# A change to a kernel

A Trainium2 kernel in raw Bass. Each change is traced through the code before it is run; then its result is given, and at the end why.

## The inputs

From the reference program:

~~~python
kernel_name = 'mk_pixart_seq_d4_seqx_r4_d05e4d'
~~~

The reference program's inputs, by name, type and shape:

~~~text
x: float32 [2, 1024, 256]
ctx_1024: float32 [2, 64, 256]
cond_1024: float32 [2, 256]
L0_xcond_Wq: float32 [256, 256]
L0_xcond_bq: float32 [256]
L0_xcond_Wkv: float32 [256, 512]
L0_xcond_bkv: float32 [512]
L0_xcond_Wp: float32 [256, 256]
L0_xcond_bp: float32 [256]
L0_xcond_Wss_q: float32 [256, 512]
L0_xcond_bss_q: float32 [512]
L0_xcond_Wss_kv: float32 [256, 512]
L0_xcond_bss_kv: float32 [512]
L1_xcond_ln_gamma: float32 [256]
L1_xcond_ln_beta: float32 [256]
L1_xcond_Wq: float32 [256, 256]
L1_xcond_Wk: float32 [256, 256]
L1_xcond_Wv: float32 [256, 256]
L1_xcond_router_W: float32 [768, 3]
L1_xcond_router_b: float32 [3]
L1_xcond_e_w1: float32 [3, 768, 512]
L1_xcond_e_b1: float32 [3, 512]
L1_xcond_e_w2: float32 [3, 512, 256]
L1_xcond_e_b2: float32 [3, 256]
L1_xcond_gate_w1: float32 [768, 256]
L1_xcond_gate_b1: float32 [256]
L1_xcond_gate_w2: float32 [256, 256]
L1_xcond_gate_b2: float32 [256]
L1_xcond_out_w: float32 [256, 256]
L1_xcond_out_b: float32 [256]
L2_xcond_W_mod: float32 [256, 1536]
L2_xcond_b_mod: float32 [1536]
L2_xcond_W_qkv: float32 [256, 768]
L2_xcond_b_qkv: float32 [768]
L2_xcond_W_proj: float32 [256, 256]
L2_xcond_b_proj: float32 [256]
L2_xcond_W_qc: float32 [256, 256]
L2_xcond_b_qc: float32 [256]
L2_xcond_W_kvc: float32 [256, 512]
L2_xcond_b_kvc: float32 [512]
L2_xcond_W_cproj: float32 [256, 256]
L2_xcond_b_cproj: float32 [256]
L2_xcond_W_mlp1: float32 [256, 1024]
L2_xcond_b_mlp1: float32 [1024]
L2_xcond_W_mlp2: float32 [1024, 256]
L2_xcond_b_mlp2: float32 [256]
L3_xcond_w_ada: float32 [256, 2304]
L3_xcond_b_ada: float32 [2304]
L3_xcond_w_qkv: float32 [256, 768]
L3_xcond_b_qkv: float32 [768]
L3_xcond_w_so: float32 [256, 256]
L3_xcond_b_so: float32 [256]
L3_xcond_w_q: float32 [256, 256]
L3_xcond_b_q: float32 [256]
L3_xcond_w_kv: float32 [256, 512]
L3_xcond_b_kv: float32 [512]
L3_xcond_w_co: float32 [256, 256]
L3_xcond_b_co: float32 [256]
L3_xcond_w_m1: float32 [256, 2048]
L3_xcond_b_m1: float32 [2048]
L3_xcond_w_m2: float32 [1024, 256]
L3_xcond_b_m2: float32 [256]
~~~

## The kernel

This version passes the check below. Parts that the changes do not touch are left out, as marked.

~~~python
from contextlib import ExitStack
import numpy as np
import concourse.bass as bass
import concourse.mybir as mybir
F32 = mybir.dt.float32
F32R = mybir.dt.float32r
ALU = mybir.AluOpType
ACT = mybir.ActivationFunctionType
X = mybir.AxisListType.X
P = 128
D = 256
KC = D // P
B = 2
L = 1024
T = L // P
NB = 2
TB = T // NB
BLK = TB * P
# ... lines 19 to 21 left out
S = 64
SHIFT = 64
E = 3
RH = 512
MC = E * RH // P
# ... lines 27 to 31 left out
L1_SCALE = float(D) ** -0.5
# ... lines 33 to 57 left out
def build(nc, out, g):
    es = ExitStack()
    with es:
        base = (nc.sbuf_base + 63) // 64 * 64
        top = [base]
        def at(name, shape, dt, offset):
            return nc.alloc_sbuf_tensor_at(name, shape, dt, offset=offset)
        def keep(name, shape, dt=F32):
            size = int(np.prod(shape[1:])) * 4
            o = top[0]
            top[0] = o + (size + 31) // 32 * 32
            return at(name, shape, dt, o)
        def region(size):
            o = top[0]
            top[0] += size
            return o
        def sem(name):
            return es.enter_context(nc.semaphore(name))
        ident = keep("ident", [P, P])
        head_mask = keep("head_mask", [P, HC])
        ones_ctx = keep("ones_ctx", [P, 32])
        ones_win = keep("ones_win", [P, 2, 32])
        sel = keep("sel", [P, 4, 4, P], F32R)
        k_aug = keep("k_aug", [P, 1])
        minus_half = keep("minus_half", [P, TB])
        sel3 = keep("sel3", [E, E, P])
        b2 = keep("b2", [E, D])
        vb2 = keep("vb2", [P, D])
        vb3 = keep("vb3", [P, D])
        rb = keep("rb", [P, E])
        colT = keep("colT", [P, N_COL])
        mod2 = keep("mod2", [P, B, N_MC])
        kT2 = keep("kT2", [P, 3, KC, B, S])
# ... lines 91 to 97 stand in the diff
        kw = keep("kw", [P, KC, S + E])
        kT = keep("kT", [P, 3, KC, S])
        rc = keep("rc", [P, E])
# ... lines 101 to 106 stand in the diff
        rstd = keep("rstd", [P, NB, TB])
        mx = keep("mx", [P, 2, H])
        mm = keep("mm", [P, 2, T])
        mh = keep("mh", [P, 2, T], F32R)
        fr = keep("fr", [P, 2, TB, 4])
        r1m = keep("r1m", [P, NB, TB])
        lg = keep("lg", [P, NB, TB, E])
        rm = keep("rm", [P, NB, TB])
        RA = region(40 * 1024 + 64)
        RC1 = region(34 * 1024)
        RC2 = region(24 * 1024)
        RF = region(48 * 1024)
        assert top[0] <= nc.sbuf_usable_end, (top[0], nc.sbuf_usable_end)
        K1 = 1024
        def weights(start, items):
            made, o = [], start
            for name, shape in items:
                made.append(at(name, shape, F32, o))
                o += (int(np.prod(shape[1:])) * 4 + 31) // 32 * 32
            return made, o
        (wq0, wp0, w1, wg1, w2, wg2, wout, wv2, wqk2), e0 = weights(RA, [
            ("wq0", [P, KC, D]), ("wp0", [P, KC, D]), ("w1", [P, E, KC, RH]), ("wg1", [P, KC, D]),
            ("w2", [P, MC, D]), ("wg2", [P, KC, D]), ("wout", [P, KC, D]),
            ("wv2", [P, KC, D]), ("wqk2", [P, KC, 2 * D])])
        assert e0 <= RC1
        (wproj, wqc, wcp, wm1, wm2, wqkv3, wso, wq3, wco), e1 = weights(RC1, [
            ("wproj", [P, KC, D]), ("wqc", [P, KC, D]), ("wcp", [P, KC, D]), ("wm1", [P, KC, HID]),
            ("wm2", [P, NC_HID, D]), ("wqkv3", [P, KC, 3 * D]), ("wso", [P, KC, D]), ("wq3", [P, KC, D]),
            ("wco", [P, KC, D])])
        assert e1 <= RC2
# ... lines 137 to 151 stand in the diff
        s_mrow = [s_mrow01[:, 0], s_mrow01[:, 1], s_mrow2, s_mrow01[:, 0]]
        xhat = at("xhat", [P, T, D], F32, RF)
        yT = at("yT", [P, NB, KC, BLK], F32, RF)
        qT = at("qT", [P, NB, KC, BLK], F32, RF + 8 * K1)
        oT = at("oT", [P, NB, KC, BLK], F32, RF + 8 * K1)
        ring = at("ring", [P, 4, BLK], F32, RF + 16 * K1)
        kblk = at("kblk", [P, KC, HC, S], F32, RF + 16 * K1)
        rs = at("rs", [P, BLK], F32, RF + 20 * K1)
        m8 = at("m8", [P, 2, H, TOPK], F32, RF + 22 * K1)
        prob = at("prob", [P, 2, 1024], F32, RF + 24 * K1)
        probT = at("probT", [P, 2, HC, P], F32, RF + 32 * K1)
        vx = at("vx", [P, HC, 64], F32, RF + 40 * K1)
# ... lines 164 to 175 stand in the diff
        kx = at("kx", [P, 4, L], F32R, RA + 16 * K1)
        dense = [at(n, [P, L], F32R, o) for n, o in (("q_hi", RC2 + 8 * K1), ("q_lo", RA + 32 * K1),
                                                     ("k_hi", RC2), ("k_lo", RC2 + 4 * K1))]
        v2 = at("v2", [P, T, H * VS + HD], F32, RC2 + 12 * K1)
        pt = at("pt", [P, 8, L], F32, RF + 16 * K1)
        full = [hT[:, qk].rearrange("p c q -> p (c q)") for qk in range(2)]
        accS = at("accS", [P, 2, BLK], F32, RF + 8 * K1)
        mt = at("mt", [P, T, P], F32, RF + 12 * K1)
        w1s = at("w1s", [P, 2, KC, HID], F32R, RA)
        w2s = at("w2s", [P, 2, NC_HID, D], F32R, RA + 16 * K1)
        hs = at("hs", [P, NB, 2, KC, BLK], F32R, RF + 24 * K1)
        gelu = at("gelu", [P, 4, BLK], F32, RA + 32 * K1)
        gelus = [at("gelu_hi", [P, 4, BLK], F32R, RF + 16 * K1), at("gelu_lo", [P, 4, BLK], F32R, RF + 40 * K1)]
        gate3 = [at("gate3_0", [P, 4, BLK], F32, RA), at("gate3_1", [P, 4, BLK], F32, RF + 16 * K1)]
        up3 = [at("up3_0", [P, 4, BLK], F32, RA + 8 * K1), at("up3_1", [P, 4, BLK], F32, RF + 24 * K1)]
        taken = at("taken", [P, 2, H * S], F32, RA + 16 * K1)
        prob3 = at("prob3", [P, 3, H * S], F32, RA + 24 * K1)
        v3 = at("v3", [P, T, H, 32], F32, RA)
        kT3 = at("kT3", [P, NB, KC, BLK], F32, RA + 16 * K1)
        ps = es.enter_context(nc.psum_tensor("ps", [P, 8, 512], F32))
        consts_ld, ident_ld, rows_ld, ctx_ld = sem("consts_ld"), sem("ident_ld"), sem("rows_ld"), sem("ctx_ld")
        s_mod_ld, s_kv_ld, s_l1_ld, rc1_ld = sem("s_mod_ld"), sem("s_kv_ld"), sem("s_l1_ld"), sem("rc1_ld")
        ra_ld, rc2_ld, out_stored = sem("ra_ld"), sem("rc2_ld"), [sem("out_stored0"), sem("out_stored1")]
        x_ld = [sem("x_ld0"), sem("x_ld1")]
        set_pe, set_act, set_dve, set_pool = sem("set_pe"), sem("set_act"), sem("set_dve"), sem("set_pool")
        mrow_done, mrow_copied = sem("mrow_done"), sem("mrow_copied")
        dve_step, ctx_var, ctx_rstd = sem("dve_step"), sem("ctx_var"), sem("ctx_rstd")
        begun = sem("begun")
        ve_ready, rstd_ready, xhat_ready = sem("ve_ready"), sem("rstd_ready"), sem("xhat_ready")
        ln_turned, hT_ready = sem("ln_turned"), sem("hT_ready")
        q_done, qT_ready = sem("q_done"), sem("qT_ready")
        kblk_ready, s_ready, s_read, p_exp, p_turned, pT_ready = (sem(n) for n in (
            "kblk_ready", "s_ready", "s_read", "p_exp", "p_turned", "pT_ready"))
        ts_ready, ts_read, top_marked, top_sub, top_exp, top_ready, tp_turned, tpT_ready, tpv_done, to_ready, to_turned, toT_ready = (sem(n) for n in (
# ... lines 210 to 217 stand in the diff
            "g1_done", "g1_ready", "g2_done", "gT_ready", "pbc_done", "pbc_ready"))
        mt_clear, ot_turned, passed = sem("mt_clear"), sem("ot_turned"), sem("passed")
        h1_done, h1_act, h1_ready, w2_done, rT_ready = (sem(n) for n in (
            "h1_done", "h1_act", "h1_ready", "w2_done", "rT_ready"))
        h2_done, h2_ready, w22_done = sem("h2_done"), sem("h2_ready"), sem("w22_done")
        h3_done, h3_read, h3_ready, w32_done = sem("h3_done"), sem("h3_read"), sem("h3_ready"), sem("w32_done")
        v_done, v_ready, v2_clear = sem("v_done"), sem("v_ready"), sem("v2_clear")
        ring_ready, ring_read, spread_read, hi_ready, lo_ready, full_done, full_ready = (sem(n) for n in (
            "ring_ready", "ring_read", "spread_read", "hi_ready", "lo_ready", "full_done", "full_ready"))
        st_ready, pt_ready, pv2_done, acc_read, mt_ready = (sem(n) for n in (
            "st_ready", "pt_ready", "pv2_done", "acc_read", "mt_ready"))
        w_hi, w_split, hs_lo, h2_lo = sem("w_hi"), sem("w_split"), sem("hs_lo"), sem("h2_lo")
        qk3_done, qk3_ready, v3_done, v3_ready, v3_clear = (sem(n) for n in (
            "qk3_done", "qk3_ready", "v3_done", "v3_ready", "v3_clear"))
        wk_ready, ws_ready, ws_read, wp_exp, wp_turned, wpT_ready, wpv_done, wo_ready = (sem(n) for n in (
            "wk_ready", "ws_ready", "ws_read", "wp_exp", "wp_turned", "wpT_ready", "wpv_done", "wo_ready"))
        block = es.enter_context(nc.Block())
        def rows(a):
# ... lines 236 to 242 left out
        def load_rows(eng, first, last):
            r = 0
            for i, name in enumerate(vectors):
# ... lines 246 to 253 left out
                if first <= i < last:
                    eng.dma_start(s_rows[r:r + n, :], a[0:n * P].rearrange("(n p) -> n p", p=P)).then_inc(rows_ld, 16)
# ... lines 256 to 258 left out
        def _(sp):
            sp.dma_start(s_ctx[:, :], g["ctx_1024"].rearrange("b s d -> (b s) d")).then_inc(ctx_ld, 16)
            sp.dma_start(ident[:, :], g["c_ident"]).then_inc(ident_ld, 16)
            load_rows(sp, 0, len(vectors))
            for tile, name in ((s_q1, "L1_xcond_Wq"), (s_k1, "L1_xcond_Wk"), (s_v1, "L1_xcond_Wv")):
                sp.dma_start(tile[:, :, :], rows(g[name])).then_inc(s_l1_ld, 16)
            for e in range(E):
                sp.dma_start(s_ev[:, e, :, :], rows(g["L1_xcond_e_w1"][e, D:2 * D, :])).then_inc(s_l1_ld, 16)
                sp.dma_start(s_an[:, e, :, :], rows(g["L1_xcond_e_w1"][e, 2 * D:3 * D, :])).then_inc(s_l1_ld, 16)
            for tile, name, part in ((s_gev, "L1_xcond_gate_w1", 1), (s_gan, "L1_xcond_gate_w1", 2),
                                     (s_rev, "L1_xcond_router_W", 1), (s_ran, "L1_xcond_router_W", 2)):
                sp.dma_start(tile[:, :, :], rows(g[name][part * D:(part + 1) * D, :])).then_inc(s_l1_ld, 16)
# ... lines 271 to 276 left out
            for tile, name, a, z in ((vb2, "L2_xcond_b_qkv", 2 * D, 3 * D), (vb3, "L3_xcond_b_qkv", 2 * D, 3 * D),
                                     (rb, "L1_xcond_router_b", 0, E)):
                sp.dma_start(tile[:, :], g[name][a:z].unsqueeze(0).broadcast_to([P, z - a])).then_inc(consts_ld, 16)
            for i, name in enumerate(("L0_xcond_bkv", "L2_xcond_b_kvc", "L3_xcond_b_kv")):
                sp.dma_start(s_vb[:, i, :], g[name][D:2 * D].unsqueeze(0).broadcast_to([P, D])).then_inc(consts_ld, 16)
            sp.dma_start(b2[:, :], g["L1_xcond_e_b2"]).then_inc(consts_ld, 16)
            def load_ra():
                for tile, name in ((wq0, "L0_xcond_Wq"), (wp0, "L0_xcond_Wp"), (wg2, "L1_xcond_gate_w2"),
                                   (wout, "L1_xcond_out_w")):
                    sp.dma_start(tile[:, :, :], rows(g[name])).then_inc(ra_ld, 16)
                sp.dma_start(wqk2[:, :, :], rows(g["L2_xcond_W_qkv"][:, 0:2 * D])).then_inc(ra_ld, 16)
                sp.dma_start(wv2[:, :, :], rows(g["L2_xcond_W_qkv"][:, 2 * D:3 * D])).then_inc(ra_ld, 16)
                for e in range(E):
                    sp.dma_start(w1[:, e, :, :], rows(g["L1_xcond_e_w1"][e, 0:D, :])).then_inc(ra_ld, 16)
                sp.dma_start(wg1[:, :, :], rows(g["L1_xcond_gate_w1"][0:D, :])).then_inc(ra_ld, 16)
                sp.dma_start(kw[:, :, S:], rows(g["L1_xcond_router_W"][0:D, :])).then_inc(ra_ld, 16)
                sp.dma_start(w2[:, :, :], g["L1_xcond_e_w2"].rearrange("e (k p) n -> p (e k) n", p=P)).then_inc(ra_ld, 16)
            load_ra()
            def load_x0(b):
                sp.dma_start(x[:, 0:TB, :], g["x"][b, SHIFT:SHIFT + BLK, :].rearrange("(t p) d -> p t d", p=P)).then_inc(x_ld[0], 16)
            def sequence(b, more):
                xb = g["x"][b, :, :]
                sp.wait_ge(out_stored[1], b * 48 + 1)
                sp.dma_start(x[:, TB:T - 1, :], xb[SHIFT + BLK:L - SHIFT, :].rearrange("(t p) d -> p t d", p=P)).then_inc(x_ld[1], 16)
# ... lines 301 to 304 left out
                sp.dma_start(w3a[:, :, :], rows(g["L3_xcond_w_m1"])).then_inc(rc2_ld, 16)
                sp.dma_start(w3b[:, :, :], rows(g["L3_xcond_w_m2"])).then_inc(rc2_ld, 16)
# ... lines 307 to 310 left out
                sp.dma_start(ob[SHIFT:SHIFT + BLK, :].rearrange("(t p) d -> p t d", p=P), x[:, 0:TB, :]).then_inc(out_stored[0], 16)
# ... lines 312 to 315 left out
                sp.dma_start(ob[SHIFT + BLK:L - SHIFT, :].rearrange("(t p) d -> p t d", p=P), x[:, TB:T - 1, :]).then_inc(out_stored[1], 16)
# ... lines 317 to 323 left out
            sp.wait_ge(out_stored[0], B * 16)
            sp.wait_ge(out_stored[1], B * 48 + 1)
            sp.wait_ge(ra_ld, (B + 1) * N_RA)
        @block.tensor
        def _(pe):
# ... lines 329 to 341 left out
            pe.transpose(ps[:, 0, 0:N_COL], s_rows[0:N_COL, :], ident[0:N_COL, 0:N_COL]).then_inc(set_pe, 1)
# ... lines 343 to 397 left out
            for i, (bank, w) in enumerate(((3, s_kv0), (6, s_kvc), (7, s_kv3))):
                for b in range(B):
                    for c in range(KC):
                        ins = pe.matmul(ps[:, bank, b * D:(b + 1) * D], s_ctxT[:, i, c, b, :, :].rearrange("p a s -> p (a s)"),
                                        w[:, c, D:2 * D], start=c == 0, stop=c == KC - 1)
            ins.then_inc(set_pe, 1)
            pe.wait_ge(set_dve, 5)
            for i in range(KC):
                for j in range(KC):
# ... lines 407 to 425 stand in the diff
                def ln(i, k, bank=None):
                    pe.wait_ge(xhat_ready, b * 2 * N_LN + 2 * i + k + 1)
                    turn_block(k, xhat, bank).then_inc(ln_turned, 1)
                def query(i, k, ln_i, w):
# ... lines 430 to 505 left out
                pe.wait_ge(begun, b + 1)
                context_attention(0, 0, 0, wq0, 0, wp0)
                def evidence_scores(k):
# ... lines 509 to 513 left out
                    ins.then_inc(p1s_done, 1)
                def gate_tokens(k):
                    for m in range(KC):
                        for c in range(KC):
                            pe.matmul(ps[:, 4 * k + 1 + m, :], wg1[:, c, m * P:(m + 1) * P], hT[:, k, c, :], start=c == 0, stop=False)
                def turn_evidence(k):
# ... lines 520 to 535 stand in the diff
                gate_tokens(0)
                ln(1, 1)
                turn_evidence(0)
                evidence_scores(1)
                add_evidence(0)
# ... lines 541 to 543 left out
                for k in range(NB):
                    pe.wait_ge(lg_ready, b * NB + k + 1)
                    pe.sem_inc(passed, 1)
                    for t in range(TB):
                        ins = pe.transpose(ps[0:E, 4 * k + 3, t * P:(t + 1) * P], lg[:, k, t, :], ident[:, :])
# ... lines 549 to 554 left out
                for k in range(NB):
                    pe.wait_ge(pT_made, b * NB + k + 1)
                    pe.wait_ge(gT_ready, b * NB + k + 1)
                    for e in range(E):
                        ins = pe.matmul(ps[:, 4 * k + e, :], sel3[:, e, :], pT[:, k, :], start=True, stop=True)
                    ins.then_inc(pbc_done, 1)
                n0 = b * 2 * MC
# ... lines 562 to 566 left out
                for k in range(NB):
                    pe.wait_ge(pbc_ready, b * NB + NB)
                    for m in range(KC):
                        pe.matmul(ps[:, 4 + 2 * k + m, :], b2[:, m * P:(m + 1) * P], pT[:, k, :], start=True, stop=False)
                    for m in range(MC + 2):
                        n = k * MC + m
                        if m < MC:
                            if n >= 4:
                                pe.wait_ge(h1_act, n0 + n - 3)
# ... lines 576 to 582 stand in the diff
                                ins = pe.matmul(ps[:, 4 + 2 * k + j, :], w2[:, m - 2, j * P:(j + 1) * P], ring[:, (n - 2) % 4, :],
                                                start=False, stop=m == MC + 1)
                            ins.then_inc(w2_done, 1)
                        if k == 1 and m == 3:
                            routed_out(0)
# ... lines 588 to 607 left out
                def take(sem, n):
# ... lines 609 to 612 left out
                    read_by[place] = sem, n
# ... lines 614 to 937 left out
        def _(act):
            def affine(dst, src, scale, bias):
                return act.activation(dst, src, ACT.Identity, bias=bias, scale=scale)
            for tile, name in ((s_ss_q, "L0_xcond_Wss_q"), (s_ss_kv, "L0_xcond_Wss_kv"), (s_mod, "L2_xcond_W_mod"),
                               (s_ada, "L3_xcond_w_ada")):
                act.dma_start(tile[:, :, :], rows(g[name])).then_inc(s_mod_ld, 16)
            for tile, name in ((s_kv0, "L0_xcond_Wkv"), (s_kvc, "L2_xcond_W_kvc"), (s_kv3, "L3_xcond_w_kv")):
                act.dma_start(tile[:, :, :], rows(g[name])).then_inc(s_kv_ld, 16)
            act.wait_ge(set_dve, 2)
            act.wait_ge(set_pool, 1)
            cond = colT[:, C_COND:C_COND + B * KC].rearrange("p (b c) -> p c b", c=KC)
            act.activation(s_silu[:, :, 0:B], cond, ACT.Silu).then_inc(set_act, 1)
            act.activation(s_cond[:, :, 0:B], cond, ACT.Copy)
            for bb in range(B):
                for c in range(KC):
                    col = C_COND + bb * KC + c
                    ins = act.activation(s_crep[:, c, bb, :], colT[:, col:col + 1].broadcast_to([P, P]), ACT.Copy)
            ins.then_inc(set_act, 1)
            act.wait_ge(set_pe, 2)
            for v in (1, 2):
                for c in range(KC):
                    for dup in range(2):
                        ins = act.activation(s_ctxT[:, v, c, :, dup, :], ps[:, 1 + v, c * P:(c + 1) * P].rearrange("p (b s) -> p b s", b=B), ACT.Copy)
            ins.then_inc(set_act, 1)
            for r, parts in enumerate((((P, 0, 512),), ((P, 0, 512),), ((64, 0, 256), (32, 256, 512)), ((P, 0, 256), (96, 256, 512)))):
                act.wait_ge(mrow_done, r + 1)
                for n, o, z in parts:
                    ins = act.activation(s_mrow[r][0:n, o:z], ps[0:n, 4 + r, o:z], ACT.Copy)
                ins.then_inc(mrow_copied, 1)
# ... lines 967 to 977 stand in the diff
            act.wait_ge(set_dve, 7)
            for tile, name in ((wproj, "L2_xcond_W_proj"), (wqc, "L2_xcond_W_qc"), (wcp, "L2_xcond_W_cproj"),
                               (wm1, "L2_xcond_W_mlp1"), (wm2, "L2_xcond_W_mlp2"), (wqkv3, "L3_xcond_w_qkv"),
                               (wso, "L3_xcond_w_so"), (wq3, "L3_xcond_w_q"), (wco, "L3_xcond_w_co")):
                act.dma_start(tile[:, :, :], rows(g[name])).then_inc(rc1_ld, 16)
            with act.Fori(0, B) as b:
                act.wait_ge(begun, b + 1)
                def ln(i, k, cols, bank=None):
                    bank = 4 * k if bank is None else bank
                    act.wait_ge(ln_turned, b * 2 * N_LN + 2 * i + k + 1)
                    for c in range(KC):
                        if cols is None:
                            ins = act.activation(hT[:, k, c, :], ps[:, bank + c, :], ACT.Copy)
                        else:
                            table, scale, bias = cols
                            ins = affine(hT[:, k, c, :], ps[:, bank + c, :], table[:, scale + c:scale + c + 1], table[:, bias + c:bias + c + 1])
                        if i == 4:
                            ins = affine(hs[:, k, 0, c, :], ps[:, bank + c, :], table[:, scale + c:scale + c + 1], table[:, bias + c:bias + c + 1])
# ... lines 996 to 1006 left out
                def context_attention(i, norm, norm_cols, col, done, scale, bias, next_ln, cols):
                    u0 = b * 2 * T + T * i
                    def exp(t):
                        act.wait_ge(s_read, u0 + t + 1)
                        act.activation(prob[:, t % 2, :], prob[:, t % 2, :], ACT.Exp, scale=QK_SCALE).then_inc(p_exp, 1)
                    def copy(t):
# ... lines 1013 to 1015 left out
                        act.activation(probT[:, t % 2, :, :], ps[:, 4:6, :].rearrange("p a (j q) -> p (a j) q", q=P), ACT.Copy).then_inc(pT_ready, 1)
                    def outputs(t):
                        act.wait_ge(o_turned, u0 + t + 1)
                        act.activation(oT[:, t // TB, :, t % TB * P:(t % TB + 1) * P], ps[:, 7, t % 2 * D:(t % 2 + 1) * D].rearrange("p (c q) -> p c q", c=KC),
                                       ACT.Copy).then_inc(oT_ready, 1)
# ... lines 1021 to 1025 left out
                    for t in range(T + 2):
                        if t + 1 < T:
                            exp(t + 1)
                        if t < T:
                            copy(t)
                        if t >= 2:
                            outputs(t - 2)
                        if t == T - 2:
                            act.wait_ge(y_done, b * 12 + done + 1)
                            residual(0, 0, scale, bias)
                    act.wait_ge(y_done, b * 12 + done + 2)
                    residual(1, 6, scale, bias)
                    ln(next_ln, 0, cols)
# ... lines 1039 to 1048 stand in the diff
                evidence_exp(1)
                evidence_turned(1)
                for k in range(NB):
                    act.wait_ge(lg_sub, b * NB + k + 1)
                    act.activation(lg[:, k, :, :], lg[:, k, :, :], ACT.Exp).then_inc(lg_exp, 1)
                for k in range(NB):
                    act.wait_ge(g1_done, b * NB + k + 1)
                    for m in range(KC):
                        ins = act.activation(g1[k][:, m, :], ps[:, 4 * k + 1 + m, :], ACT.Silu, bias=mod[:, M_HB + MC + m:M_HB + MC + m + 1])
                    ins.then_inc(g1_ready, 1)
                for k in range(NB):
                    act.wait_ge(lg_turned, b * NB + k + 1)
                    act.activation(pT[:, k, :], ps[0:E, 4 * k + 3, :], ACT.Copy).then_inc(pT_made, 1)
# ... lines 1062 to 1072 left out
                def routed(k):
                    act.wait_ge(w2_done, n0 + k * MC + MC)
# ... lines 1075 to 1077 left out
                for n in range(NB * MC):
                    act.wait_ge(h1_done, n0 + n + 1)
# ... lines 1080 to 1096 left out
                def high_parts(c, qk):
                    if c == 0:
                        affine(dense[2 * qk][:, :], place(), 1.0, colT[:, C_BQ2 + (C_BK2 - C_BQ2) * qk:C_BQ2 + (C_BK2 - C_BQ2) * qk + 1]).then_inc(hi_ready, 1)
                    else:
                        act.activation(dense[2 * qk][:, :], full[qk], ACT.Copy).then_inc(hi_ready, 1)
                def spread(p, qk):
                    if qk == 0:
                        act.activation(qx[:, p % 4, :], place(), ACT.Copy).then_inc(spread_read, 1)
                    else:
                        affine(kx[:, p % 4, :], place(), 1.0, k_aug[:, 0:1]).then_inc(spread_read, 1)
                def probabilities(p, u):
                    for half in range(2):
# ... lines 1109 to 1112 left out
                        act.activation(pt[:, u % 8, half * 512:(half + 1) * 512], ps[:, 4 + n % 3, :], ACT.Exp, scale=QK_SCALE).then_inc(pt_ready, 1)
                def outputs(p):
# ... lines 1115 to 1117 left out
                    act.activation(accS[:, p % 2, :], ps[:, 7, :], ACT.Copy).then_inc(acc_read, 1)
# ... lines 1119 to 1187 left out
                def window_exp(u):
                    act.wait_ge(ws_read, u0 + u + 1)
                    act.activation(prob[:, u % 2, :], prob[:, u % 2, :], ACT.Exp, scale=QK_SCALE).then_inc(wp_exp, 1)
                def window_copy(u):
# ... lines 1192 to 1194 left out
                    act.activation(wprobT[:, u % 2, :, :], ps[:, 4:6, :].rearrange("p a (j q) -> p (a j) q", q=P), ACT.Copy).then_inc(wpT_ready, 1)
# ... lines 1196 to 1208 left out
                def top_copy(t):
# ... lines 1210 to 1212 left out
                    act.activation(prob3[:, t % 3, :], ps[:, 0:2, :].rearrange("p a n -> p (a n)"), ACT.Copy).then_inc(ts_read, 1)
                def exp(t):
                    act.wait_ge(top_sub, t0 + t + 1)
                    act.activation(prob3[:, t % 3, :], prob3[:, t % 3, :], ACT.Exp, scale=QK_SCALE).then_inc(top_exp, 1)
                def turned(t):
                    for half in range(2):
# ... lines 1219 to 1221 left out
                        act.activation(probT[:, t % 2, 4 * half:4 * half + 4, :], ps[:, 2 + half, :].rearrange("p (j q) -> p j q", q=P), ACT.Copy).then_inc(tpT_ready, 1)
                def outputs3(t):
                    act.wait_ge(to_turned, t0 + t + 1)
                    act.activation(oT[:, t // TB, :, t % TB * P:(t % TB + 1) * P], ps[:, 2, 0:D].rearrange("p (c q) -> p c q", c=KC), ACT.Copy).then_inc(toT_ready, 1)
# ... lines 1226 to 1287 left out
        def _(dve):
            steps = [0]
            def link(ins):
                steps[0] += 1
                ins.then_inc(dve_step, 1)
                dve.wait_ge(dve_step, steps[0])
# ... lines 1294 to 1297 left out
            dve.tensor_scalar(s_st[:, 9:10], s_st[:, 7:8], EPS6, None, ALU.add).then_inc(ctx_var, 1)
# ... lines 1299 to 1309 left out
            def plus_biases(first, bank, lot, lots, chunks):
                n = lots * chunks
                rows = ps[:, bank, :].rearrange("p (q i s) -> p s i q", q=4, i=4)
# ... lines 1313 to 1321 left out
            for i, m in enumerate(GATED):
                o = M_BG + KC * i
                ins = dve.tensor_tensor(mod2[:, :, o:o + KC], mod2[:, :, m:m + KC],
                                        colT[:, o:o + KC].unsqueeze(1).broadcast_to([P, B, KC]), ALU.mult)
            link(ins)
            dve.wait_ge(set_pe, 2)
            for c in range(KC):
                for b in range(B):
                    for dup in range(2):
                        ins = dve.tensor_scalar(s_ctxT[:, 0, c, b, dup, :], ps[:, 1, c * P + b * S:c * P + (b + 1) * S],
                                                mod2[:, b, M_SC_KV + c:M_SC_KV + c + 1], mod2[:, b, M_SH_KV + c:M_SH_KV + c + 1], ALU.mult, ALU.add)
            ins.then_inc(set_dve, 1)
            dve.wait_ge(set_pe, 4)
            plus_biases(M_HB, 7, 0, E, RH // P)
            plus_biases(M_HB + MC, 7, E, 1, KC)
            for b in range(B):
                dve.tensor_tensor(rc2[:, b, :], ps[:, 7, 480 + 4 * b:480 + 4 * b + E], rb[:, :], ALU.add)
            dve.wait_ge(set_pe, 5)
            dve.tensor_copy(s_wqT[:, :, :].rearrange("p j i -> p (j i)"), ps[:, 6, :]).then_inc(set_dve, 1)
            dve.wait_ge(set_pe, 6)
            for m in range(KC):
                for i, (bank, slot, col) in enumerate(((0, m, C_BK0), (0, KC + m, C_BKC), (1, m, C_BK3C))):
# ... lines 1344 to 1350 stand in the diff
                for b in range(B):
                    for odd in range(2):
                        r = slice(S * odd, S * odd + S)
                        ins = dve.tensor_tensor(v_ctx2[r, b, i, :, HD * odd:HD * odd + HD],
                                                ps[r, bank, b * D:(b + 1) * D].rearrange("p (j c) -> p j c", c=2 * HD)[:, :, HD * odd:HD * odd + HD],
                                                s_vb[r, i, :].rearrange("p (j c) -> p j c", c=2 * HD)[:, :, HD * odd:HD * odd + HD], ALU.add)
# ... lines 1357 to 1361 left out
            with dve.Fori(0, B) as b:
                dve.sem_clear(dve_step)
                steps[0] = 0
                def statistics(i, k):
                    for t in range(TB):
                        ins = dve.bn_stats(st[:, k, t, :], x[:, TB * k + t, :])
                    link(ins)
# ... lines 1369 to 1371 left out
                    dve.tensor_scalar(ve[:, k, :], mv[:, k, :, 1], EPS5 if i < 2 else EPS6, None, ALU.add).then_inc(ve_ready, 1)
# ... lines 1373 to 1390 left out
                def build_keys(i):
# ... lines 1392 to 1395 left out
                    dve.tensor_copy(vx[:, :, 2 * HD:], ones_ctx[:, :].unsqueeze(1).broadcast_to([P, HC, 64 - 2 * HD])).then_inc(kblk_ready, 1)
                def outputs(t, bank, u0, done, turned, ready):
# ... lines 1398 to 1403 left out
                    dve.tensor_tensor(o_tok[:, t % 2, :].rearrange("p (j a d) -> p j a d", j=HC, a=2), o[:, :, 0:2 * HD].rearrange("p j (a d) -> p j a d", a=2),
                                      r.unsqueeze(3).broadcast_to([P, HC, 2, HD]), ALU.mult).then_inc(ready, 1)
                def context_attention(i, step):
# ... lines 1407 to 1409 left out
                    def centre(t):
# ... lines 1411 to 1414 left out
                        dve.tensor_tensor(prob[:, t % 2, :].rearrange("p (h s) -> p h s", s=S), heads(t),
                                          mx[:, t % 2, :].unsqueeze(2).broadcast_to([P, H, S]), ALU.subtract).then_inc(s_read, 1)
# ... lines 1417 to 1420 left out
                    for t in range(T + 1):
# ... lines 1422 to 1425 left out
                        if t == T - 1:
                            link(residual(step, 0))
                            statistics(step + 1, 0)
                    normalise(step + 1, 0)
                dve.wait_ge(x_ld[0], b * 16 + 16)
                statistics(0, 0)
                dve.wait_ge(set_act, 4)
                dve.tensor_copy(mod[:, :], mod2[:, b, :])
# ... lines 1434 to 1441 stand in the diff
                statistics(0, 1)
                build_keys(0)
                normalise(0, 1)
                context_attention(0, 0)
                link(residual(0, 1))
                statistics(1, 1)
                def evidence(k):
                    return ps[:, 4 * k + 3, 0:TB * (S + E)].rearrange("p (t n) -> p t n", n=S + E)
                def evidence_centre(k):
# ... lines 1451 to 1467 stand in the diff
                                           rc[:, :].unsqueeze(1).broadcast_to([P, TB, E]), ALU.add))
                    link(dve.tensor_tensor(lg[:, k, :, :], lg[:, k, :, :], evidence(k)[:, :, S:], ALU.add))
                    link(dve.tensor_reduce(rm[:, k, :], lg[:, k, :, :], X, ALU.max))
                    dve.tensor_tensor(lg[:, k, :, :], lg[:, k, :, :], rm[:, k, :].unsqueeze(2).broadcast_to([P, TB, E]), ALU.subtract).then_inc(lg_sub, 1)
                for k in range(NB):
                    dve.wait_ge(lg_exp, b * NB + k + 1)
                    link(dve.tensor_reduce(rm[:, k, :], lg[:, k, :, :], X, ALU.add))
                    link(dve.reciprocal(rm[:, k, :], rm[:, k, :]))
                    dve.tensor_tensor(lg[:, k, :, :], lg[:, k, :, :], rm[:, k, :].unsqueeze(2).broadcast_to([P, TB, E]), ALU.mult).then_inc(lg_ready, 1)
                dve.wait_ge(pbc_ready, b * NB + NB)
                n0 = b * NB * MC
                def gated(k):
                    dve.wait_ge(y_done, b * 12 + 2 + k + 1)
                    for m in range(KC):
                        ins = dve.scalar_tensor_tensor(yT[:, k, m, :], ps[:, 4 + 2 * k + m, :], colT[:, C_OUTB + m:C_OUTB + m + 1], gT[:, k, m, :], ALU.add, ALU.mult)
# ... lines 1483 to 1490 left out
                for n in range(NB * MC):
                    dve.wait_ge(h1_act, n0 + n + 1)
                    dve.tensor_tensor(ring[:, n % 4, :], ring[:, n % 4, :], p_bc[:, n // MC, n % MC // 4, :], ALU.mult).then_inc(h1_ready, 1)
# ... lines 1494 to 1514 left out
                def low_parts(qk):
                    dve.wait_ge(hi_ready, b * 2 * KC + qk + 1)
                    col = (C_BQ2, C_BK2)[qk]
                    dve.scalar_tensor_tensor(dense[2 * qk + 1][:, :], place(), colT[:, col:col + 1], dense[2 * qk][:, :].bitcast(F32),
                                             ALU.add, ALU.subtract).then_inc(ring_read, 1)
                def query_maximum(u):
                    e, t = 1 - u % 2, u // 2
                    return dve.tensor_reduce(mm[:, e, t:t + 1], place(), X, ALU.max).then_inc(ring_read, 1)
                def maxima(p):
                    dve.wait_ge(ring_read, b * N_SCORE + reads())
                    link(dve.tensor_copy(mh[:, :, :], mm[:, :, :]))
                    cols = mt[:, :, :].rearrange("p t (e c) -> p e t c", e=2)
                    dve.tensor_copy(cols[:, :, :, 48], mh[:, :, :].bitcast(F32))
                    dve.tensor_tensor(cols[:, :, :, 49], mm[:, :, :], mh[:, :, :].bitcast(F32), ALU.subtract).then_inc(mt_ready, 1)
                    dve.wait_ge(mt_ready, b * NP + p + 1)
                def add_maxima(p):
                    dve.tensor_tensor(qx[:, p % 4, :], place(), qx[:, p % 4, :].bitcast(F32), ALU.add).then_inc(ring_read, 1)
# ... lines 1532 to 1567 left out
                def tokens_lo(k):
                    dve.wait_ge(hT_ready, b * (2 * N_LN + 2) + 10 + k + 1)
                    dve.tensor_tensor(hs[:, k, 1, :, :], hT[:, k, :, :], hs[:, k, 0, :, :].bitcast(F32), ALU.subtract).then_inc(hs_lo, 1)
                def hidden_lo(n):
                    dve.wait_ge(h2_ready, n0 + n + 1)
                    dve.tensor_tensor(gelus[1][:, n % 4, :], gelu[:, n % 4, :], gelus[0][:, n % 4, :].bitcast(F32), ALU.subtract).then_inc(h2_lo, 1)
# ... lines 1574 to 1602 left out
                def window_centre(u):
                    dve.wait_ge(ws_ready, w0 + u + 1)
                    sc = ps[:, 2 * (u % 2):2 * (u % 2) + 2, :].rearrange("p a (h s) -> p (a h) s", s=P)
# ... lines 1606 to 1608 left out
                    dve.tensor_tensor(prob[:, u % 2, :].rearrange("p (h s) -> p h s", s=P), sc,
                                      mx[:, u % 2, 0:HC].unsqueeze(2).broadcast_to([P, HC, P]), ALU.subtract).then_inc(ws_read, 1)
                def window_divide(u):
# ... lines 1612 to 1615 left out
                    dve.tensor_tensor(oT[:, t // TB, c, t % TB * P:(t % TB + 1) * P], ps[:, 6 + u % 2, 0:P], r, ALU.mult).then_inc(wo_ready, 1)
# ... lines 1617 to 1662 left out
                def mask(t):
                    dve.wait_ge(top_exp, t0 + t + 1)
                    dve.scalar_tensor_tensor(prob3[:, t % 3, :], taken[:, t % 2, :], LOWEST, prob3[:, t % 3, :], ALU.is_equal, ALU.mult).then_inc(top_ready, 1)
# ... lines 1666 to 1668 left out
                def times(n):
                    k, m = n // NC_HID, n % NC_HID
                    dve.wait_ge(h3_read, n0 + n + 1)
                    dve.tensor_tensor(gate3[k][:, m % 4, :], gate3[k][:, m % 4, :], up3[k][:, m % 4, :], ALU.mult).then_inc(h3_ready, 1)
                def add(k, bank):
# ... lines 1674 to 1730 left out
        def _(pool):
            pool.memset(s_silu[:, :, :], 0.0)
            pool.memset(s_cond[:, :, :], 0.0)
            pool.memset(minus_half[:, :], -0.5).then_inc(set_pool, 1)
            pool.wait_ge(set_pool, 1)
            pool.wait_ge(ctx_var, 1)
            pool.tensor_tensor(s_st[:, 10:12], s_st[:, 8:10], minus_half[:, 0:2], ALU.pow).then_inc(ctx_rstd, 1)
            with pool.Fori(0, B) as b:
                def ln(i, blocks=range(NB)):
                    for k in blocks:
# ... lines 1741 to 1746 stand in the diff
                pool.memset(mt[:, :, :], 0.0).then_inc(mt_clear, 1)
                ln(2)
                pool.wait_ge(y_turned, b * 2 * N_RES + 4)
                pool.sem_inc(passed, 1)
                pool.memset(v2[:, :, H * VS:], 0.0)
                pool.memset(v2[:, :, 0:H * VS].rearrange("p t (h d) -> p t h d", d=VS)[:, :, :, HD:VS], 1.0).then_inc(v2_clear, 1)
                for qk in range(2):
                    pool.wait_ge(hi_ready, b * 2 * KC + 2 + qk + 1)
                    pool.tensor_tensor(dense[2 * qk + 1][:, :], full[qk], dense[2 * qk][:, :].bitcast(F32), ALU.subtract).then_inc(lo_ready, 1)
# ... lines 1756 to 1759 left out
                for i, (parts, w) in enumerate(((w1s, wm1), (w2s, wm2))):
                    pool.tensor_copy(parts[:, 0, :, :], w[:, :, :]).then_inc(w_hi, 1)
                    pool.wait_ge(w_hi, b * 2 + i + 1)
                    pool.tensor_tensor(parts[:, 1, :, :], w[:, :, :], parts[:, 0, :, :].bitcast(F32), ALU.subtract).then_inc(w_split, 1)
# ... lines 1764 to 1772 left out
                for u in range(N_UNIT):
# ... lines 1774 to 1778 left out
                    pool.tensor_tensor(wkblk[:, u % 2, :, :], kT3[:, t // TB, c, t % TB * P:(t % TB + 1) * P].unsqueeze(1).broadcast_to([P, HC, P]),
                                       head_mask[:, :].unsqueeze(2).broadcast_to([P, HC, P]), ALU.mult).then_inc(wk_ready, 1)
                ln(6)
                t0 = b * T
                def centre(t):
                    pool.wait_ge(top_marked, t0 + t + 1)
                    sc = prob3[:, t % 3, :].rearrange("p (h s) -> p h s", s=S)
                    pool.tensor_tensor(sc, sc, m8[:, t % 2, :, 0].unsqueeze(2).broadcast_to([P, H, S]), ALU.subtract).then_inc(top_sub, 1)
# ... lines 1787 to 1826 left out
~~~

## The check

Each version is built for the chip and then run in the instruction-level simulator with its race detector on. The run must end, and the outputs must be finite and agree with the reference within bounds. A version can fail by a data race, a semaphore race, a deadlock, NaN or inf, wrong values, a read of memory that it has not written, or a refusal by the build. The simulator fills memory that was never written with NaN and refuses most reads of bytes that still belong to an earlier tile.

## Change 1, to the kernel above

~~~diff
--- before.py
+++ after.py
@@ -91,7 +91,7 @@
         v_ctx2 = keep("v_ctx2", [P, B, 3, HC, 32])
         kw2 = keep("kw2", [P, KC, B, S])
         N_VW = E * RH + D + E
-        vw2 = keep("vw2", [S, B, N_VW])
+        vw2 = keep("vw2", [P, B, N_VW])
         rc2 = keep("rc2", [P, B, E])
         mod = keep("mod", [P, N_MC])
         v_ctx = keep("v_ctx", [P, 3, HC, 32])
@@ -101,6 +101,7 @@
         x = keep("x", [P, T, D])
         s_sel = at("s_sel", [P, 4, 4, P], F32, top[0])
         hT = keep("hT", [P, NB, KC, BLK])
+        s_st = at("s_st", [P, 16], F32, top[0])
         st = keep("st", [P, NB, TB, 6])
         mv = keep("mv", [P, NB, TB, 2])
         ve = keep("ve", [P, NB, TB])
@@ -137,15 +138,15 @@
         (w3a, w3b), e2 = weights(RC2, [("w3a", [P, KC, 2 * HID]), ("w3b", [P, NC_HID, D])])
         assert e2 <= RF
         (s_mrow01, s_mrow2, s_ss_q, s_ss_kv, s_mod, s_ada, s_kv0, s_q1, s_k1, s_v1, s_ev, s_an, s_gev, s_gan, s_rev, s_ran, s_kvc, s_kv3,
-         s_rows, s_ctxT, s_k1T, s_wqT, s_vT, s_crep, s_vb, s_silu, s_cond, s_st), e3 = weights(RC1, [
+         s_rows, s_ctxT, s_k1T, s_wqT, s_vT, s_crep, s_vb, s_silu, s_cond), e3 = weights(RC1, [
              ("s_mrow01", [P, 2, 512]), ("s_mrow2", [P, 512]), ("s_ss_q", [P, KC, 2 * D]), ("s_ss_kv", [P, KC, 2 * D]), ("s_mod", [P, KC, 6 * D]),
              ("s_ada", [P, KC, 9 * D]), ("s_kv0", [P, KC, 2 * D]), ("s_q1", [P, KC, D]), ("s_k1", [P, KC, D]),
              ("s_v1", [P, KC, D]), ("s_ev", [P, E, KC, RH]), ("s_an", [P, E, KC, RH]), ("s_gev", [P, KC, D]),
              ("s_gan", [P, KC, D]), ("s_rev", [P, KC, E]), ("s_ran", [P, KC, E]), ("s_kvc", [P, KC, 2 * D]),
              ("s_kv3", [P, KC, 2 * D]), ("s_rows", [P, P]),
              ("s_ctxT", [P, 3, KC, B, 2, S]), ("s_k1T", [P, KC, B * S]), ("s_wqT", [P, KC, D]),
-             ("s_vT", [P, KC, B * S]), ("s_crep", [P, KC, B, P]), ("s_vb", [P, 3, D]), ("s_silu", [P, KC, 32]), ("s_cond", [P, KC, 32]),
-             ("s_st", [P, 16])])
+             ("s_vT", [P, KC, B, 2, S]), ("s_crep", [P, KC, B, P]), ("s_vb", [P, 3, D]), ("s_silu", [P, KC, 32]), ("s_cond", [P, KC, 32]),
+             ])
         assert e3 <= nc.sbuf_usable_end, e3
         s_ctx = at("s_ctx", [P, D], F32, RC1)
         s_xh = at("s_xh", [P, 3, D], F32, RC1 + K1)
@@ -164,12 +165,13 @@
         o_tok = at("o_tok", [P, 2, D], F32, RF + 42 * K1)
         wprobT = at("wprobT", [P, 2, HC, P], F32, RF + 32 * K1)
         wkblk = at("wkblk", [P, 2, HC, P], F32, RF + 40 * K1)
-        vw = at("vw", [S, N_VW], F32, RC2)
-        p1T = at("p1T", [S, NB, BLK], F32, RC2 + 8 * K1)
+        vw = at("vw", [P, N_VW], F32R, RC2)
+        p1T = at("p1T", [P, NB, BLK], F32R, RC2 + 8 * K1)
+        p1lo = at("p1lo", [S, NB, BLK], F32R, RF + 8 * K1)
         gT = at("gT", [P, NB, KC, BLK], F32, RC2 + 12 * K1)
         g1 = [at("g1_0", [P, KC, BLK], F32, RC2 + 20 * K1), at("g1_1", [P, KC, BLK], F32, RF + 44 * K1)]
-        p1 = at("p1", [P, NB, TB, S], F32, RF + 24 * K1)
-        pT = at("pT", [E, NB, BLK], F32, RF + 26 * K1)
+        p1 = at("p1", [P, NB, TB, 2, S], F32, RF + 24 * K1)
+        pT = at("pT", [E, NB, BLK], F32, RF + 28 * K1)
         p_bc = at("p_bc", [P, NB, E, BLK], F32, RF + 32 * K1)
         rT = [at("rT_0", [P, KC, BLK], F32, RF + 44 * K1), at("rT_1", [P, KC, BLK], F32, RC2 + 20 * K1)]
         qx = at("qx", [P, 4, L], F32R, RA)
@@ -210,8 +212,8 @@
             "ts_ready", "ts_read", "top_marked", "top_sub", "top_exp", "top_ready", "tp_turned", "tpT_ready", "tpv_done", "to_ready", "to_turned", "toT_ready"))
         pv_done, o_ready, o_turned, oT_ready = sem("pv_done"), sem("o_ready"), sem("o_turned"), sem("oT_ready")
         y_done, yT_ready, y_turned, x_final = sem("y_done"), sem("yT_ready"), sem("y_turned"), sem("x_final")
-        p1s_done, p1_sub, p1_exp, p1_ready, p1_turned, p1T_ready = (sem(n) for n in (
-            "p1s_done", "p1_sub", "p1_exp", "p1_ready", "p1_turned", "p1T_ready"))
+        p1s_done, p1_sub, p1_exp, p1_ready, p1_turned, p1T_hi, p1T_ready, vw_hi, vw_ready = (sem(n) for n in (
+            "p1s_done", "p1_sub", "p1_exp", "p1_ready", "p1_turned", "p1T_hi", "p1T_ready", "vw_hi", "vw_ready"))
         lg_done, lg_sub, lg_exp, lg_ready, lg_turned, pT_made = (sem(n) for n in (
             "lg_done", "lg_sub", "lg_exp", "lg_ready", "lg_turned", "pT_made"))
         g1_done, g1_ready, g2_done, gT_ready, pbc_done, pbc_ready = (sem(n) for n in (
@@ -407,19 +409,19 @@
                     ins = pe.matmul(ps[:, 0, i * P:(i + 1) * P], s_wqT[:, j, i * P:(i + 1) * P], s_k1T[:, j, :], start=j == 0, stop=j == KC - 1)
             for b in range(B):
                 for c in range(KC):
-                    lhsT = s_vT[:, c, b * S:(b + 1) * S]
+                    lhsT = s_vT[:, c, b, :, :].rearrange("p a s -> p (a s)")
                     st_, sp_ = c == 0, c == KC - 1
-                    pe.matmul(ps[0:S, 0, D + b * 4:D + b * 4 + E], lhsT, s_rev[:, c, :], start=st_, stop=sp_)
+                    pe.matmul(ps[:, 0, D + b * 4:D + b * 4 + E], lhsT, s_rev[:, c, :], start=st_, stop=sp_)
             for b in range(B):
                 for c in range(KC):
-                    lhsT = s_vT[:, c, b * S:(b + 1) * S]
-                    pe.matmul(ps[0:S, 1, b * D:(b + 1) * D], lhsT, s_gev[:, c, :], start=c == 0, stop=c == KC - 1)
+                    lhsT = s_vT[:, c, b, :, :].rearrange("p a s -> p (a s)")
+                    pe.matmul(ps[:, 1, b * D:(b + 1) * D], lhsT, s_gev[:, c, :], start=c == 0, stop=c == KC - 1)
             pe.wait_ge(set_dve, 6)
             for b in range(B):
                 for e in range(E):
                     for c in range(KC):
-                        lhsT = s_vT[:, c, b * S:(b + 1) * S]
-                        ins = pe.matmul(ps[0:S, 2 + b * E + e, :], lhsT, s_ev[:, e, c, :], start=c == 0, stop=c == KC - 1)
+                        lhsT = s_vT[:, c, b, :, :].rearrange("p a s -> p (a s)")
+                        ins = pe.matmul(ps[:, 2 + b * E + e, :], lhsT, s_ev[:, e, c, :], start=c == 0, stop=c == KC - 1)
             ins.then_inc(set_pe, 1)
             pe.wait_ge(set_dve, 7)
             with pe.Fori(0, B) as b:
@@ -520,16 +522,22 @@
                     pe.wait_ge(p1_ready, b * NB + k + 1)
                     pe.sem_inc(passed, 1)
                     for t in range(TB):
-                        ins = pe.transpose(ps[0:S, 4 * k, t * P:(t + 1) * P], p1[:, k, t, :], ident[:, :])
+                        ins = pe.transpose(ps[:, 4 * k, t * P:(t + 1) * P], p1[:, k, t, :, :].rearrange("p a s -> p (a s)"), ident[:, :])
                     ins.then_inc(p1_turned, 1)
+                def through_evidence(bank, m, k):
+                    pe.matmul(ps[:, bank, :], vw[:, m * P:(m + 1) * P], p1T[:, k, :], start=False, stop=False)
+                    return pe.matmul(ps[:, bank, :], vw[0:S, m * P:(m + 1) * P], p1lo[:, k, :], start=False, stop=True)
                 def add_evidence(k):
                     pe.wait_ge(p1T_ready, b * NB + k + 1)
+                    if k == 0:
+                        pe.wait_ge(vw_ready, b + 1)
                     for t in range(TB):
-                        ins = pe.matmul(ps[:, 4 * k, t * E:(t + 1) * E], p1T[:, k, t * P:(t + 1) * P],
-                                        vw[:, MC * P + D:MC * P + D + E], start=True, stop=True)
+                        rows, cols = slice(t * P, (t + 1) * P), slice(MC * P + D, MC * P + D + E)
+                        pe.matmul(ps[:, 4 * k, t * E:(t + 1) * E], p1T[:, k, rows].bitcast(F32), vw[:, cols].bitcast(F32), start=True, stop=False)
+                        ins = pe.matmul(ps[:, 4 * k, t * E:(t + 1) * E], p1lo[:, k, rows].bitcast(F32), vw[0:S, cols].bitcast(F32), start=False, stop=True)
                     ins.then_inc(lg_done, 1)
                     for m in range(KC):
-                        ins = pe.matmul(ps[:, 4 * k + 1 + m, :], vw[:, (MC + m) * P:(MC + m + 1) * P], p1T[:, k, :], start=False, stop=True)
+                        ins = through_evidence(4 * k + 1 + m, MC + m, k)
                     ins.then_inc(g1_done, 1)
                 evidence_scores(0)
                 residual(0, 1, True)
@@ -576,7 +584,7 @@
                             bank = n % 4
                             for c in range(KC):
                                 pe.matmul(ps[:, bank, :], w1[:, m // 4, c, m % 4 * P:(m % 4 + 1) * P], hT[:, k, c, :], start=c == 0, stop=False)
-                            pe.matmul(ps[:, bank, :], vw[:, m * P:(m + 1) * P], p1T[:, k, :], start=False, stop=True).then_inc(h1_done, 1)
+                            through_evidence(bank, m, k).then_inc(h1_done, 1)
                         if m >= 2:
                             pe.wait_ge(h1_ready, n0 + n - 1)
                             for j in range(KC):
@@ -967,11 +975,11 @@
             act.wait_ge(set_pe, 8)
             for bb in range(B):
                 for e in range(E):
-                    act.activation(vw2[:, bb, e * RH:(e + 1) * RH], ps[0:S, 2 + bb * E + e, :], ACT.Copy)
-                act.activation(vw2[:, bb, MC * P:MC * P + D], ps[0:S, 1, bb * D:(bb + 1) * D], ACT.Copy)
+                    act.activation(vw2[:, bb, e * RH:(e + 1) * RH], ps[:, 2 + bb * E + e, :], ACT.Copy)
+                act.activation(vw2[:, bb, MC * P:MC * P + D], ps[:, 1, bb * D:(bb + 1) * D], ACT.Copy)
             act.wait_ge(set_dve, 7)
             for bb in range(B):
-                ins = act.activation(vw2[:, bb, MC * P + D:MC * P + D + E], ps[0:S, 0, D + bb * 4:D + bb * 4 + E], ACT.Copy)
+                ins = act.activation(vw2[:, bb, MC * P + D:MC * P + D + E], ps[:, 0, D + bb * 4:D + bb * 4 + E], ACT.Copy)
             ins.then_inc(set_act, 1)
             act.wait_ge(set_pe, 8)
             act.wait_ge(set_act, 4)
@@ -1039,10 +1047,10 @@
                 context_attention(0, 0, (mod, M_SC_Q, M_SH_Q), C_BQ0, 0, None, colT[:, C_BP0:C_BP0 + KC], 1, (colT, C_GAMMA, C_BETA))
                 def evidence_exp(k):
                     act.wait_ge(p1_sub, b * NB + k + 1)
-                    act.activation(p1[:, k, :, :], p1[:, k, :, :], ACT.Exp, scale=L1_SCALE).then_inc(p1_exp, 1)
+                    act.activation(p1[:, k, :, 0, :], p1[:, k, :, 0, :], ACT.Exp, scale=L1_SCALE).then_inc(p1_exp, 1)
                 def evidence_turned(k):
                     act.wait_ge(p1_turned, b * NB + k + 1)
-                    act.activation(p1T[:, k, :], ps[0:S, 4 * k, :], ACT.Copy).then_inc(p1T_ready, 1)
+                    act.activation(p1T[:, k, :], ps[:, 4 * k, :], ACT.Copy).then_inc(p1T_hi, 1)
                 evidence_exp(0)
                 ln(1, 1, (colT, C_GAMMA, C_BETA))
                 evidence_turned(0)
@@ -1344,7 +1352,8 @@
                     dve.tensor_scalar(kT2[:, i, m, :, :], ps[:, bank, slot * P:(slot + 1) * P].rearrange("p (b s) -> p b s", b=B),
                                       colT[:, col + m:col + m + 1], None, ALU.add)
                 dve.tensor_copy(s_k1T[:, m, :], ps[:, 1, (KC + m) * P:(KC + m + 1) * P])
-                ins = dve.tensor_copy(s_vT[:, m, :], ps[:, 2, m * P:(m + 1) * P])
+                for dup in range(2):
+                    ins = dve.tensor_copy(s_vT[:, m, :, dup, :], ps[:, 2, m * P:(m + 1) * P].rearrange("p (b s) -> p b s", b=B))
             ins.then_inc(set_dve, 1)
             dve.wait_ge(set_pe, 7)
             for i, bank in enumerate((3, 6, 7)):
@@ -1434,8 +1443,7 @@
                 dve.tensor_copy(v_ctx[:, :, :, :], v_ctx2[:, b, :, :, :])
                 dve.tensor_copy(kT[:, :, :, :], kT2[:, :, :, b, :])
                 dve.tensor_copy(kw[:, :, 0:S], kw2[:, :, b, :])
-                dve.tensor_copy(rc[:, :], rc2[:, b, :])
-                dve.tensor_copy(vw[:, :], vw2[:, b, :]).then_inc(begun, 1)
+                dve.tensor_copy(rc[:, :], rc2[:, b, :]).then_inc(begun, 1)
                 dve.wait_ge(begun, b + 1)
                 normalise(0, 0)
                 dve.wait_ge(x_ld[1], b * 48 + 48)
@@ -1451,17 +1459,24 @@
                     dve.wait_ge(p1s_done, b * NB + k + 1)
                     sc = evidence(k)[:, :, 0:S]
                     link(dve.tensor_reduce(r1m[:, k, :], sc, X, ALU.max))
-                    dve.tensor_tensor(p1[:, k, :, :], sc, r1m[:, k, :].unsqueeze(2).broadcast_to([P, TB, S]), ALU.subtract).then_inc(p1_sub, 1)
+                    dve.tensor_tensor(p1[:, k, :, 0, :], sc, r1m[:, k, :].unsqueeze(2).broadcast_to([P, TB, S]), ALU.subtract).then_inc(p1_sub, 1)
                 def evidence_divide(k):
                     dve.wait_ge(p1_exp, b * NB + k + 1)
-                    link(dve.tensor_reduce(r1m[:, k, :], p1[:, k, :, :], X, ALU.add))
+                    link(dve.tensor_reduce(r1m[:, k, :], p1[:, k, :, 0, :], X, ALU.add))
                     link(dve.reciprocal(r1m[:, k, :], r1m[:, k, :]))
-                    dve.tensor_tensor(p1[:, k, :, :], p1[:, k, :, :], r1m[:, k, :].unsqueeze(2).broadcast_to([P, TB, S]), ALU.mult).then_inc(p1_ready, 1)
+                    for copy in (1, 0):
+                        ins = dve.tensor_tensor(p1[:, k, :, copy, :], p1[:, k, :, 0, :], r1m[:, k, :].unsqueeze(2).broadcast_to([P, TB, S]), ALU.mult)
+                    ins.then_inc(p1_ready, 1)
+                def evidence_lo(k):
+                    dve.wait_ge(p1T_hi, b * NB + k + 1)
+                    dve.tensor_tensor(p1lo[:, k, :], ps[0:S, 4 * k, :], p1T[0:S, k, :].bitcast(F32), ALU.subtract).then_inc(p1T_ready, 1)
                 evidence_centre(0)
                 normalise(1, 1)
                 evidence_divide(0)
+                evidence_lo(0)
                 evidence_centre(1)
                 evidence_divide(1)
+                evidence_lo(1)
                 for k in range(NB):
                     dve.wait_ge(lg_done, b * NB + k + 1)
                     link(dve.tensor_tensor(lg[:, k, :, :], ps[:, 4 * k, 0:TB * E].rearrange("p (t e) -> p t e", e=E),
@@ -1741,6 +1756,10 @@
                         pool.wait_ge(ve_ready, b * 2 * N_LN + 2 * i + k + 1)
                         pool.tensor_tensor(rstd[:, k, :], ve[:, k, :], minus_half[:, :], ALU.pow).then_inc(rstd_ready, 1)
                 ln(0)
+                pool.tensor_copy(vw[:, :], vw2[:, b, :]).then_inc(vw_hi, 1)
+                pool.wait_ge(vw_hi, b + 1)
+                pool.tensor_tensor(vw[S:2 * S, :], vw2[S:2 * S, b, :], vw[S:2 * S, :].bitcast(F32), ALU.subtract).then_inc(vw_ready, 1)
+                pool.wait_ge(vw_ready, b + 1)
                 ln(1)
                 pool.wait_ge(y_done, b * 12 + 2)
                 pool.sem_inc(passed, 1)
~~~

### Trace

1. Hunks, in order.
 - `vw2` goes from `[S, B, N_VW]` to `[P, B, N_VW]`.
 - `s_st` leaves the RC1 list and sits where `st` starts.
 - `s_vT` gains a dup axis of 2.
 - `vw` and `p1T` become 128 partitions of F32R. `p1lo` is new at RF+8K. `p1` doubles, and `pT` moves to RF+28K.
 - Semaphores `p1T_hi`, `vw_hi`, `vw_ready` are new.
 - PE setup: banks 0, 1 and 2..7 are written on 128 partitions.
 - PE loop: 128-wide transposes, `through_evidence`, a wait on `vw_ready`.
 - ACT: `vw2` copies on all partitions, exp on copy 0, and `p1T` increments `p1T_hi`.
 - DVE: duplicated `s_vT`, no `vw` copy, two-copy divide, `evidence_lo`.
 - Pool: builds `vw` after `ln(0)`.

2. Space. The per-partition size of `vw2` is unchanged: 2·1795·4 = 14360 bytes. `s_vT` goes from 1024 to 2048 bytes and `s_st` (64) leaves. The setup list from RC1 sums as follows: 4096+2048+4096+4096+12288+18432 = 45056; +4096+3·2048 = 55296; +2·12288 = 79872; +4096+64 = 84032; +8192+512+6144+1024+2048 = 101952; +2048 (`s_vT`) +2048+3072+512 = 109632. The three regions behind RC1 hold 106 KiB = 108544, so `e3` ends 1088 bytes past `top[0]`, where it was 128 before. The kept tiles come to about 60896 bytes plus `colT`, `mod2` and `mod`, whose widths are left out, and `nc.sbuf_base` is also unprinted. With RA and the other regions the total lands near 208 KiB, so the margin is small. The exact total cannot be formed; this stays a residual risk.

3. Does `s_st` at `st` harm anything? `s_sel` starts where `hT` does and takes 16·128·4 = 8192 bytes, the size of `hT` (2·2·512·4), so it ends where `s_st` begins. `st` has 192 bytes, so 64 fit. The first `st` write is `bn_stats` inside DVE's loop, after the setup statistics. Pool reads `s_st[:, 8:10]` before `ctx_rstd`. DVE's consumption of that result is in left-out lines, but belongs to setup. No conflict is printed.

4. Setup duplication. DVE writes `s_vT[:, m, :, dup, :]` from bank 2 as `(b s)`, shape [128, 2, 64], for both dups before the increment to `set_dve` 5. PE reads `s_vT[:, c, b, :, :]` as [128, 128], so output partitions 64..127 repeat 0..63. Banks 0, 1 and 2 were read before that increment. Banks 3, 6, 7 are read by `v_ctx2` on both halves, and PE waits for `set_dve` 6 before writing banks 2..7; that increment sits in left-out lines after the loop. ACT reads banks 1..7 after `set_pe` 8 and bank 0 after `set_dve` 7. All 1795 columns of `vw2` are written: 1536 + 256 + 3.

5. Does Pool read `vw2` too early for b=0? The `ve_ready` increment for block 0 precedes DVE's `dve.wait_ge(set_act, 4)`. However `ln(0)` also waits for `ve_ready` 2, from `statistics(0, 1)`, which follows that wait. ACT increments `set_act` on silu (1), crep (2), ctxT (3) and the last `vw2` copy (4). Closed by the second block's wait.

6. Could Pool overwrite RC2 in b=1 while PE still reads `w3a`? The removed DVE copy wrote `vw` at the start of the iteration. Pool's copy now follows `ve_ready` b·2·N_LN+2, which DVE raises later than that point. Whatever ordered the old copy orders this one, through DVE. For b=0 the bytes are `s_ada` (RC1+26624..45056), whose PE reads precede `set_pe` 8, and hence `set_act` 4.

7. Pool's own steps. `tensor_copy(vw, vw2[:, b, :])` raises `vw_hi` to b+1, and Pool waits for it. Then `vw[S:2*S]` becomes `vw2` minus its rounded value. Both inputs and the output start at partition 64, all in SBUF. The Trainium skill's GPSIMD page says a Pool instruction reading what another core wrote needs a semaphore wait; one is there. PE waits `vw_ready >= b + 1` in `add_evidence(0)`, ahead of every `vw` read. The counts 1 and 2 have one producer each and no clear.

8. `evidence_divide`. Copy 1 is computed from copy 0 first, then copy 0 is scaled in place. The reverse order would scale twice; `(1, 0)` avoids it. Is the unlinked write after read safe? The second instruction is behind the first on DVE, whose queue the skill gives as strict FIFO, and it consumes nothing the first produced, but no wait stands between them. `p1_ready` hangs on the second, so both halves precede PE's transpose. Whether queue order alone is enough for this write after read stays a doubt.

9. Transpose and split for k=0. PE waits `p1_ready`, writes bank 0 in four 128-column pieces over 128 partitions, and increments `p1_turned`. ACT writes `p1T` and raises `p1T_hi`. DVE waits for that, reads `ps[0:S, 0, :]`, writes `p1lo`, and raises `p1T_ready`. PE then writes logits into bank 0. ACT and DVE never read bank 0 together, and PE writes it after both. For k=1, bank 4 and the counts 2 (b=0) and 4 (b=1) follow the same chain.

10. Deadlock? DVE: `normalise(1, 1)`, `evidence_divide(0)`, `evidence_lo(0)`, `evidence_centre(1)`. PE: `ln(1, 1)`, `turn_evidence(0)`, `evidence_scores(1)`, `add_evidence(0)`. ACT: `ln(1, 1)`, `evidence_turned(0)`, `evidence_exp(1)`. `evidence_lo(0)` needs the first transpose, which needs only the divide before it; `evidence_scores(1)` precedes the PE wait on `p1T_ready`. Pool's additions wait only on itself before `ln(1)`. No cycle appears.

11. Overlays. `p1` is 4096 bytes, RF+24K..28K; `pT` is RF+28K..32K; `p_bc` starts at RF+32K. The old `prob` slots there were read by PE before `evidence_scores(0)`, whose increment DVE waits for. `p1lo` is RF+8K..12K, block 0 of `oT`; PE's projections from it precede `turn_evidence(0)` in program order, and the skill's TensorE page says matmuls complete in that order. Could Pool's `mt` memset hit `p1lo`? `mt` is RF+12K..16K, so no. `accS` shares the bytes, but is written after later PE work.

12. Values. The K=128 product gives hi·hi on rows 0..63 plus vw_lo·p_hi on 64..127. The K=64 product gives vw_hi·p_lo. Only lo·lo is lost. Both operands are F32R in `through_evidence` and both F32 in the logits. Per t, `start=True` then `start=False` hit the same three columns; the next t's clear meets a finished group. `w1` groups start in the same bank, so the following products add. The local name `rows` shadows only inside `add_evidence`.

13. Weighing. No certain fault emerges. The riskiest new access is Pool's read of `vw2` and write of `vw`, closed by `pool.wait_ge(ve_ready, ...)` for block 1. What remains is the small space margin of step 2 and the unlinked copies of step 8. The forecast is a pass.

Verdict before the run: it passes the check (chance of passing: 81 in 100).

### Result

The version passed the check.

## Why change 1 passed

A near version failed with a data race:

~~~text
RaceCondition: Serialization hazard (Pool instruction with Q7 core 0 reading SBUF partitions 64-79 then Pool instruction with Q7 core 4 reading SBUF partitions 64-79): the earlier instruction is Pool instruction #13 and engine Pool is only synchronized with Pool instructions through #12 when the current instruction issues; two Q7 cores both reading, or both writing, the same 16 SBUF partitions at the same time can corrupt data and hang the Pool engine (seen on trn2 hardware). Make the Pool engine wait for the earlier instruction's completion before it issues the current one.
Earlier instruction:
[cut]
~~~

From that version to this one:

~~~diff
--- before.py
+++ after.py
@@ -1760,4 +1760,5 @@
                 pool.wait_ge(vw_hi, b + 1)
                 pool.tensor_tensor(vw[S:2 * S, :], vw2[S:2 * S, b, :], vw[S:2 * S, :].bitcast(F32), ALU.subtract).then_inc(vw_ready, 1)
+                pool.wait_ge(vw_ready, b + 1)
                 ln(1)
                 pool.wait_ge(y_done, b * 12 + 2)
~~~

The place that could most easily break is on Pool, around the subtract on `vw[S:2 * S, :]`. Its operands start at partition 64, and Q7 cores are counted from an operand's start partition, so core 0 reads partitions 64 to 79. The instruction ahead (`tensor_copy` on `vw`) and the one behind (`ln(1)`'s pow on `ve` and `minus_half`) start at 0, so their core 4 reads those partitions.

`pool.wait_ge(vw_hi, b + 1)` separates the copy from the subtract. `pool.wait_ge(vw_ready, b + 1)` separates the subtract from `ln(1)`. The near version lacks only that second wait. Its message has core 0, then core 4, reading partitions 64-79, with Pool synchronized only through #12; the earlier instruction #13 is likely the subtract and the later one likely the first pow of `ln(1)`. The `ve_ready` wait inside `ln(1)` follows DVE's work and says nothing about Pool's own subtract.

The deciding rule comes from the message: two Q7 cores may not both read, or both write, the same 16 partitions at once. The GPSIMD page supplies the background that consecutive Pool instructions are no barrier between cores.

On a chip. No chip run of this version is shown, and a pass in the simulator leaves that open.

The trace in hindsight. The forecast was right, but the deciding reason is missing. Step 7 checks only the wait before the subtract, as a read of written data. It gives `vw_ready` only to PE, and step 10 mentions Pool's self-waits only for deadlock. No step asks what the second self-wait prevents, and step 13 calls Pool's read of `vw2` and write of `vw` riskiest only for the order against other engines, which it closes with the `ve_ready` wait.

Step 10 is false in "which needs only the divide before it": PE runs `ln(1, 1)` before `turn_evidence(0)`, and that waits on `xhat_ready` for block 1. DVE issues `normalise(1, 1)` before `evidence_lo(0)`, so no cycle follows.

Step 2's sums recount to 109632, 1088 and 60896. The pass settles its space doubt, and step 8's for the checker. Steps 3 and 4 rested partly on left-out lines.

To carry over. When a change adds a Pool instruction whose operands start at a partition other than 0, check every Pool instruction ahead of it or behind it that no wait or explicit drain separates from it for different Q7 cores reading, or writing, the same 16 partitions. Where two collide, find between them a Pool wait that covers the earlier instruction's completion, or an explicit drain, even where no data passes between them.
